# A change to a kernel

A Trainium2 kernel in raw Bass. Each change is traced through the code before it is run; then its result is given, and at the end why.

## The kernel

This version passes the check below. Parts that the changes do not touch are left out, as marked.

~~~python
from contextlib import ExitStack
import concourse.bass as bass
from concourse import mybir
F32 = mybir.dt.float32
F32R = mybir.dt.float32r
BF16 = mybir.dt.bfloat16
F16 = mybir.dt.float16
U32 = mybir.dt.uint32
U16 = mybir.dt.uint16
U8 = mybir.dt.uint8
ALU = mybir.AluOpType
ACT = mybir.ActivationFunctionType
AX_X = mybir.AxisListType.X
P = 128
B, S, E = 16, 64, 256
H = 16
D = E // H
F = 1024
TILES = B * S // P
HALF = TILES // 2
HT = HALF * P
EC = E // P
HC = P // D
UNITS = TILES * EC
FC = F // P
BLOCK = 32
KB = P // BLOCK
LN_EPS = 1e-5
ACT_SCALE = 1024.0
MASKED = -1e30
OTHER_ROW = -2e30
# ... lines 32 to 44 stand in the diff
        add("stats", (n, t), "dve", 0.9, before)
        add("rstd", (n, t), "pool", 0.5, [("stats", (n, t))])
        reused = [("turn", (n, t - len(ring)))] if t >= len(ring) else []
        add("norm", (n, t), "dve", 0.35, [("rstd", (n, t))] + reused)
        last = ("low", (t,)) if n == LN3 else ("turn_copy", (n, t))
        add("turn", (n, t), "pe", 0.45, [("norm", (n, t))], [ln_bank(n, t)], last)
# ... lines 51 to 56 stand in the diff
            layer_norm(LN1, t, [])
            add("add_bo", (t,), "pool", 0.65, [("norm", (LN1, t))])
# ... lines 59 to 67 stand in the diff
            add("v_own", (h, pair), "dve", 0.8, [("v_copy", (h, pair)), ("prepare", ())])
        add("v_move", (h,), "sp", 2.5, [("v_copy", (h, 1))] + ([("v_spread", (0,))] if h else []))
        add("v_spread", (h,), "act", 1.0, [("v_move", (h,)), ("prepare", ())])
    add("prepare", (), "pool", 9.0, [("rstd", (LN1, HALF - 1))])
    add("qk_bias", (), "dve", 0.4, [("stats", (LN1, 1))])
# ... lines 73 to 79 stand in the diff
        add("exp", (u,), "act", 0.55, [("centre", (u,))])
        add("sum", (u,), "dve", 0.95, [("exp", (u,))])
        add("normalise", (u,), "pool", 1.05, [("sum", (u,))])
# ... lines 83 to 92 left out
        reused = [("x_prob_T", (t - 2,))] if t >= 2 else [("x_table", ())]
# ... lines 94 to 103 left out
    for m in (UP, DOWN):
# ... lines 105 to 108 left out
        parts = 2 if m == UP else 1
        for j in range(parts):
            add("scale_T", (m, j), "pe", 0.45, [("binade", (m,))], [6], ("scale_copy", (m, j)))
            add("scale_copy", (m, j), "act", 0.5, [("scale_T", (m, j))])
        for s in range(4):
# ... lines 114 to 138 stand in the diff
    table = stages()
    names = {}
    for name, at in table:
# ... lines 142 to 146 left out
    for key, (_, _, after, _, _) in table.items():
# ... lines 148 to 156 left out
    ended, bank_reader, free_at = {}, {}, {}
    left = {key: len(after) for key, (_, _, after, _, _) in table.items()}
    ready = {key for key in table if not left[key]}
    order = []
    while ready:
# ... lines 162 to 168 stand in the diff
        engine = table[first][0]
        limit = starts[first] + patience
        key = max((k for k in starts if table[k][0] == engine and starts[k] <= limit), key=lambda k: way[k])
        _, us, _, banks, read_by = table[key]
# ... lines 173 to 185 left out
def decoder_layer(nc, x, ctx, ctx_by_feature, ctx_mask, Wq_T, bq, Wk_T, bk, Wv_T, bv, Wo_T, bo, W_up, W_up_T,
                  b_up, W_down, W_down_T, b_down, ident_heads, alibi, block_of_row, out):
    order = schedule()
    with ExitStack() as stack:
        def sb(name, shape, dt=F32):
            return stack.enter_context(nc.sbuf_tensor(name, shape, dt))
        def sem(name):
            return stack.enter_context(nc.semaphore(name))
        x_sb = sb("x_sb", [P, TILES, E])
# ... lines 195 to 204 left out
        b_up_sb = sb("b_up_sb", [P, FC])
        bo_all = sb("bo_all", [P, E])
        b_down_all = sb("b_down_all", [P, E])
        mask_u8 = sb("mask_u8", [P, TILES, S], U8)
        x_mask = sb("x_mask", [P, TILES, P], BF16)
        valid = sb("valid", [P, TILES])
        stats = sb("stats", [P, 3, TILES, 6])
        mean_var = sb("mean_var", [P, 3, TILES, 2])
        var_eps = sb("var_eps", [P, 3, TILES])
        rstd = sb("rstd", [P, 3, TILES])
        minus_half = sb("minus_half", [P, 1])
        xn = sb("xn", [P, 6, E])
        xn_T = sb("xn_T", [P, TILES, E])
# ... lines 218 to 224 stand in the diff
        rows_f = s_sb[0:BLOCK, 0:2, :].rearrange("p r n -> p (r n)")
        s_max = sb("s_max", [P, UNITS, HC])
        s_sum = sb("s_sum", [P, UNITS, HC])
# ... lines 228 to 237 left out
        raw = sb("raw", [P, 2 * F])
        amax = sb("amax", [P, 2, 64])
# ... lines 240 to 251 stand in the diff
        w_loaded = [sem(f"w_loaded{m}") for m in range(4)]
        bqk_loaded = sem("bqk_loaded")
        b_up_loaded = sem("b_up_loaded")
        rows_loaded = sem("rows_loaded")
        bias_loaded = sem("bias_loaded")
        mask_loaded = sem("mask_loaded")
        alibi_loaded = sem("alibi_loaded")
        ctx_loaded = sem("ctx_loaded")
        raw_loaded = sem("raw_loaded")
# ... lines 261 to 267 left out
        var_ready = [sem(f"var_ready{i}") for i in range(3)]
        rstd_ready = [sem(f"rstd_ready{i}") for i in range(3)]
        xn_ready = [sem(f"xn_ready{i}") for i in range(3)]
        xn_turned = [sem(f"xn_turned{i}") for i in range(3)]
        xn_copied = [sem(f"xn_copied{i}") for i in range(3)]
# ... lines 273 to 279 stand in the diff
        scores_ready, scores_added = sem("scores_ready"), sem("scores_added")
        max_ready, centred = sem("max_ready"), sem("centred")
        exp_ready, inv_ready = sem("exp_ready"), sem("inv_ready")
        probs_ready = sem("probs_ready")
        probs_turned, probs_copied = sem("probs_turned"), sem("probs_copied")
        pv_ready, pv_copied = sem("pv_ready"), sem("pv_copied")
        bo_added, b_down_added = sem("bo_added"), sem("b_down_added")
        out_proj_ready, x1_ready = sem("out_proj_ready"), sem("x1_ready")
        x_scores_ready, x_scores_masked = sem("x_scores_ready"), sem("x_scores_masked")
        x_max_ready, x_exp_ready = sem("x_max_ready"), sem("x_exp_ready")
        x_probs_turned, x_probs_copied = sem("x_probs_turned"), sem("x_probs_copied")
        x_read_ready, x2_ready, x_scale_ready = sem("x_read_ready"), sem("x2_ready"), sem("x_scale_ready")
        amax_ready = sem("amax_ready")
        binade_ready = sem("binade_ready")
        scale_turned, scale_copied = sem("scale_turned"), sem("scale_copied")
        scale_spread, scale_ready = sem("scale_spread"), sem("scale_ready")
        quantised = sem("quantised")
# ... lines 297 to 303 stand in the diff
        raw_down = raw[:, :].rearrange("p (c n) -> p c n", c=FC)
        v2_rows = v2[:, :, :, :, :].rearrange("p (t b) g j d -> p t b g j d", b=2)
        block = stack.enter_context(nc.Block())
        def load_x_wait(eng, t):
# ... lines 308 to 326 stand in the diff
                    sp.wait_ge(v_copied, 2 * (h + 1))
                    if h == 1:
# ... lines 329 to 342 stand in the diff
                        sp.wait_ge(amax_ready, 8)
                        sp.dma_start(raw_down, W_down.rearrange("(c p) n -> p c n", p=P)).then_inc(raw_loaded, 16)
                if stage == "store":
                    t, = at
                    sp.wait_ge(final_ready, t + 1)
                    sp.dma_start(out_tiles[t], x_sb[:, t, :]).then_inc(stored, 16)
            sp.wait_ge(stored, 16 * TILES)
# ... lines 350 to 363 stand in the diff
                pool.wait_ge(rows_loaded, 16)
                pool.tensor_copy(rows[:, :], rows_f).then_inc(rows_ready, 1)
            def add_bo(t):
                pool.wait_ge(bias_loaded, 32)
# ... lines 368 to 377 stand in the diff
                    prepare()
                if stage == "add_bo":
                    add_bo(*at)
                if stage == "add_down":
                    t, = at
                    pool.wait_ge(xn_ready[LN3], t + 1)
                    pool.tensor_tensor(x_sb[:, t, :], x_sb[:, t, :], b_down_all[:, :], ALU.add).then_inc(
# ... lines 385 to 398 left out
        def _(act):
# ... lines 400 to 405 left out
            for stage, at in order:
                if stage == "turn_copy":
# ... lines 408 to 410 left out
                    if n == LN3:
                        act.activation(xn_T16[:, t, 0:E], b[:, 0:E], ACT.Copy, scale=ACT_SCALE).then_inc(
                            xn_copied[n], 1)
                    else:
                        act.activation(xn_T[:, t, :], b[:, 0:E], ACT.Copy).then_inc(xn_copied[n], 1)
                if stage == "q_copy":
                    h, c = at
                    act.wait_ge(qk_bias_ready, 2 + EC)
# ... lines 419 to 430 stand in the diff
                if stage == "v_copy":
                    h, pair = at
# ... lines 433 to 442 stand in the diff
                    act.wait_ge(v2_zeroed, 1)
                    act.wait_ge(v_loaded[h], 32)
                    for b in range(2):
                        j = 1 - b
                        act.activation(v2_rows[j * S:(j + 1) * S, h * HALF:(h + 1) * HALF, b, :, j, :],
                                       v_moved[j * S:(j + 1) * S, :, :].rearrange("p t (g d) -> p t g d", d=D),
                                       ACT.Copy).then_inc(v2_moved, 1)
# ... lines 450 to 471 left out
                if stage == "x_prob_copy":
# ... lines 473 to 476 left out
                    act.activation(xp_T[:, t % 2, :], bank[6][:, 0:P], ACT.Copy).then_inc(x_probs_copied, 1)
                if stage == "scale_copy":
# ... lines 479 to 482 left out
                    act.activation(scale_T[0:n_blocks, first:first + width], bank[6][0:n_blocks, 0:width],
                                   ACT.Copy, scale=0.25).then_inc(scale_copied, 1)
# ... lines 485 to 502 stand in the diff
            def step(instruction):
                steps[0] += 1
                instruction.then_inc(dve_step, 1)
                dve.wait_ge(dve_step, steps[0])
            def qk_bias():
                dve.wait_ge(bqk_loaded, 48)
                dve.wait_ge(const_loaded, 16)
                dve.tensor_scalar(bq_scaled[:, :], bqkv[:, 0, :], D ** -0.5, None, ALU.mult).then_inc(qk_bias_ready, 1)
                for c in range(EC):
                    dve.tensor_scalar(bk_masked[:, c, :], head_mask, bqkv[:, 1, c:c + 1], None,
# ... lines 513 to 542 stand in the diff
                if stage == "stats":
# ... lines 544 to 546 left out
                    elif n == LN2:
                        dve.wait_ge(x1_ready, t + 1)
# ... lines 549 to 557 stand in the diff
                    ring = XN_RING[n]
                    if t >= len(ring):
                        dve.wait_ge(xn_turned[n], t - len(ring) + 1)
                    dve.tensor_scalar(xn[:, ring[t % len(ring)], :], x_sb[:, t, :], mean_var[:, n, t, 0:1],
                                      rstd[:, n, t:t + 1], ALU.subtract, ALU.mult).then_inc(xn_ready[n], 1)
                if stage == "low":
                    t, = at
                    dve.wait_ge(xn_copied[LN3], t + 1)
# ... lines 566 to 580 stand in the diff
                    dve.wait_ge(v_copied, 2 * h + pair + 1)
                    for b in range(2):
                        own = slice(b * S, (b + 1) * S)
                        t = h * HALF + 2 * pair
                        dst = v2_rows[own, t:t + 2, b, :, b, :]
                        dve.tensor_copy(dst, bank[v_bank(h, pair)][own, :].rearrange(
                            "p (t g j d) -> p t g j d", t=2, j=2, d=D)[:, :, :, b, :]).then_inc(v2_own, 1)
# ... lines 588 to 652 left out
                if stage == "binade":
                    m, = at
                    dve.wait_ge(amax_ready, 4 * m + 4)
                    step(dve.tensor_scalar(amax_floor[:, m, :], amax[:, m, :], 1e-30, None, ALU.max))
# ... lines 657 to 691 stand in the diff
                                            ident)
                    last.then_inc(xn_turned[n], 1)
                if stage in ("q", "k"):
                    h, c = at
                    m = WQ if stage == "q" else WK
# ... lines 697 to 705 stand in the diff
                    last.then_inc(q_ready if stage == "q" else k_ready, 1)
                if stage == "v":
# ... lines 708 to 714 stand in the diff
                                             xn_T[:, HALF * h + 2 * pair + j, i * P:(i + 1) * P], w_T[:, WV, i, :],
                                             start=(i == 0), stop=(i == EC - 1))
                    last.then_inc(v_ready, 1)
                if stage == "scores":
                    u, = at
# ... lines 720 to 727 stand in the diff
                                         k2[:, c, :, tok], start=True, stop=True)
                    last.then_inc(scores_ready, 1)
# ... lines 730 to 736 stand in the diff
                if stage == "pv":
                    u, = at
                    t, c = divmod(u, EC)
# ... lines 740 to 746 stand in the diff
                            last = pe.matmul(dst[g * 32:(g + 1) * 32, b * S:(b + 1) * S],
                                             v2[:, 2 * t + b, pair, :, :].rearrange("p j d -> p (j d)"),
                                             p_T[:, u % 2, g, b * S:(b + 1) * S], start=True, stop=True,
                                             skip_group_check=True)
                    last.then_inc(pv_ready, 1)
                if stage == "out_proj":
# ... lines 753 to 759 stand in the diff
                    last.then_inc(out_proj_ready, 1)
                if stage == "x_scores":
# ... lines 762 to 768 stand in the diff
                    last.then_inc(x_scores_ready, 1)
# ... lines 770 to 787 stand in the diff
                        last = pe.transpose(dst[0:n_blocks, i * P:(i + 1) * P],
                                            binade[:, m, n * n_blocks:(n + 1) * n_blocks], ident)
                    last.then_inc(scale_turned, 1)
                if stage == "spread":
# ... lines 792 to 798 stand in the diff
                                         scale_T[0:EC * KB, part * 512:(part + 1) * 512], start=True, stop=True)
                    else:
                        for i in range(2):
                            c = 2 * s + i
                            last = pe.matmul(dst[:, i * E:(i + 1) * E], rows[:, c * P:(c + 1) * P],
                                             scale_T[:, F:F + E], start=True, stop=True)
# ... lines 805 to 840 stand in the diff
    return 6
def qk_bank(kind, h, c):
    if h == 0:
        return (0 if kind == "q" else 2) + c
    return 5 if kind == "q" else 7
def v_bank(h, pair):
    return 5 if h == 1 or pair == 0 else 7
# ... lines 848 to 867 left out
    row = np.arange(P)
# ... lines 869 to 874 left out
    bias = -slopes[:, None, None] * np.abs(k - q).astype(np.float32)[None]
    bias = np.where(k > q, np.float32(MASKED), bias)
    alibi = np.ascontiguousarray(bias.transpose(1, 0, 2).reshape(S, H * S).astype(np.float32))
    weight_row = np.arange(FC * P)
    block_of_row = (weight_row[None, :] // BLOCK == np.arange(FC * KB)[:, None]).astype(np.float32)
# ... lines 880 to 895 left out
~~~

## The check

Each version is built for the chip and then run in the instruction-level simulator with its race detector on. The run must end, and the outputs must be finite and agree with the reference within bounds. A version can fail by a data race, a semaphore race, a deadlock, NaN or inf, wrong values, a read of memory that it has not written, or a refusal by the build. The simulator fills memory that was never written with NaN and refuses most reads of bytes that still belong to an earlier tile.

## Change 1, to the kernel above

~~~diff
--- before.py
+++ after.py
@@ -32,13 +32,18 @@
 ROUNDER = 96.0
 EXPONENT16 = 0x7F80
 S_RING = 5
-H_RING = 3
+GT = 2
+GROUPS = TILES // GT
+GN = GT * P
+GELU_RING = 4
+H_RING = 5
 LN1, LN2, LN3 = range(3)
 UP, DOWN = range(2)
 WQ, WK, WV, WO = range(4)
 def stages():
     table = {}
     def add(name, at, engine, us, after=(), banks=(), read_by=None):
+        read_by = [read_by] if isinstance(read_by, tuple) else list(read_by or [])
         table[(name, at)] = (engine, us, list(after), tuple(banks), read_by)
     def layer_norm(n, t, before):
         ring = XN_RING[n]
@@ -51,6 +56,7 @@
         add("turn_copy", (n, t), "act", 0.35, [("turn", (n, t))])
         if n == LN3:
             add("low", (t,), "dve", 0.4, [("turn_copy", (n, t))])
+    keys = {}
     for h in range(2):
         tiles = range(h * HALF, (h + 1) * HALF)
         for t in tiles:
@@ -59,9 +65,15 @@
         turned = [("turn_copy", (LN1, t)) for t in tiles]
         for c in range(EC):
             add("q", (h, c), "pe", 1.75, turned, [qk_bank("q", h, c)], ("q_copy", (h, c)))
-            add("q_copy", (h, c), "act", 0.6, [("q", (h, c))])
-            add("k", (h, c), "pe", 1.75, turned, [qk_bank("k", h, c)], ("k_copy", (h, c)))
-            add("k_copy", (h, c), K_ENGINE[h, c], 5.2, [("k", (h, c))])
+            add("q_copy", (h, c), "act", 0.6, [("q", (h, c)), ("qk_bias", ())])
+            copies = [("k_copy", (h, c))] * (K_HEADS[h, c] > 0) + [("k_rest", (h, c))] * (K_HEADS[h, c] < HC)
+            add("k", (h, c), "pe", 1.75, turned, [qk_bank("k", h, c)], ("k_flat", (h, c)))
+            add("k_flat", (h, c), "act", 0.5, [("k", (h, c))] + (keys[0, c] if h else []))
+            if K_HEADS[h, c] > 0:
+                add("k_copy", (h, c), "act", 0.6 * K_HEADS[h, c], [("k_flat", (h, c)), ("qk_bias", ())])
+            if K_HEADS[h, c] < HC:
+                add("k_rest", (h, c), "dve", 0.36 * (HC - K_HEADS[h, c]), [("k_flat", (h, c)), ("qk_bias", ())])
+            keys[h, c] = copies
         for pair in range(2):
             add("v", (h, pair), "pe", 1.75, turned[:2 * pair + 2], [v_bank(h, pair)], ("v_own", (h, pair)))
             add("v_copy", (h, pair), "act", 0.8, [("v", (h, pair))] + ([("v_move", (0,))] if h else []))
@@ -73,7 +85,7 @@
     for u in range(UNITS):
         t, c = divmod(u, EC)
         h = t // HALF
-        add("scores", (u,), "pe", 1.75, [("q_copy", (h, c)), ("k_copy", (h, c))], [u % 2], ("add_max", (u,)))
+        add("scores", (u,), "pe", 1.75, [("q_copy", (h, c))] + keys[h, c], [u % 2], ("add_max", (u,)))
         reused = [("prob_T", (u - S_RING,))] if u >= S_RING else [("prepare", ())]
         add("add_max", (u,), "dve", 1.4, [("scores", (u,))] + reused)
         add("centre", (u,), "pool", 1.05, [("add_max", (u,))])
@@ -114,25 +126,29 @@
             i = 4 * m + s
             add("spread", (i,), "pe", 0.25, [("scale_copy", (m, parts - 1)), ("prepare", ())], [7],
                 ("spread_copy", (i,)))
-            add("spread_copy", (i,), "act", 0.5, [("spread", (i,))] + ([("quant", (i - 1,))] if i else []))
-            add("quant", (i,), "dve", 3.4, [("spread_copy", (i,)), ("reload", (2 * m,)), ("q", (1, 1)), ("k", (1, 1))])
+            reused = [("quant", (i // 2 - 2,))] if i >= 4 else []
+            add("spread_copy", (i,), "act", 0.5, [("spread", (i,))] + reused)
+        for s in range(2):
+            j = 2 * m + s
+            add("quant", (j,), "dve", 4.8, [("spread_copy", (2 * j + 1,)), ("reload", (2 * m,)), ("q", (1, 1)), ("k", (1, 1))] +
+                keys[1, 0] + keys[1, 1])
     add("reload", (0,), "sp", 5.0, [("amax", (UP, 3))])
-    add("reload", (1,), "sp", 5.0, [("quant", (3,))])
+    add("reload", (1,), "sp", 5.0, [("quant", (1,))])
     add("reload", (2,), "sp", 5.0, [("amax", (DOWN, 3))])
-    for h in range(2):
+    for g in range(GROUPS):
+        tiles = range(g * GT, (g + 1) * GT)
         for f in range(FC):
-            i = FC * h + f
-            lows = [("low", (t,)) for t in range(h * HALF, (h + 1) * HALF)]
-            add("up", (i,), "pe", 0.9, lows + [("quant", (3,))], [i % 2], ("gelu", (i,)))
-            add("gelu", (i,), "act", 0.6, [("up", (i,))] + ([("split", (i - 2,))] if i >= 2 else []))
-            reused = [("down", (i - H_RING,))] if i >= H_RING else []
-            add("split", (i,), "dve", 1.1, [("gelu", (i,))] + reused)
-            free = []
-            if f == 0:
-                free = [("final", (HALF - 1,))] if h else [("prob_copy", (UNITS - 2,)), ("prob_copy", (UNITS - 1,))]
-            add("down", (i,), "pe", 0.9, [("split", (i,)), ("quant", (7,))] + free)
-        for t in range(h * HALF, (h + 1) * HALF):
-            add("final", (t,), "dve", 0.4, [("down", (FC * h + FC - 1,)), ("add_down", (t,))])
+            i = FC * g + f
+            lows = [("low", (t,)) for t in tiles]
+            add("up", (i,), "pe", 0.45, lows + [("quant", (1,))], [i % 2], ("gelu", (i,)))
+            reused = [("split", (i - GELU_RING,))] if i >= GELU_RING else []
+            reused += [("down", (i - H_RING,))] if i >= H_RING else []
+            add("gelu", (i,), "act", 0.75, [("up", (i,)), ("quant", (3,))] + reused)
+            add("split", (i,), "dve", 0.4, [("gelu", (i,))])
+            banks = [2 + g % 2] if f == 0 else []
+            add("down", (i,), "pe", 0.45, [("split", (i,))], banks, ("final", (tiles[-1],)))
+        for t in tiles:
+            add("final", (t,), "dve", 0.4, [("down", (FC * g + FC - 1,)), ("add_down", (t,))])
             add("store", (t,), "sp", 1.0, [("final", (t,))])
     return table
 def schedule(hop=0.15, patience=0.3):
@@ -162,7 +178,7 @@
         starts = {}
         for key in ready:
             engine, _, after, banks, _ = table[key]
-            readers = [bank_reader[b] for b in banks if b in bank_reader]
+            readers = [r for b in banks for r in bank_reader.get(b, [])]
             if all(r in ended for r in readers):
                 starts[key] = max([free_at.get(engine, 0.0)] + [ended[o] + hop for o in after + readers])
         first = min(starts, key=lambda k: (starts[k], -way[k]))
@@ -218,7 +234,7 @@
         xn_T16 = xn_T[:, :, :].bitcast(F16)
         q_T = sb("q_T", [P, EC, B * S])
         k2 = sb("k2", [P, EC, HC, B * S])
-        v_out = sb("v_out", [P, HALF, 2, P])
+        v_out = sb("v_out", [P, HALF, P])
         v_moved = sb("v_moved", [P, HALF, P])
         v2 = sb("v2", [P, B, H // 2, 2, D])
         s_sb = sb("s_sb", [P, S_RING, HC * S])
@@ -240,12 +256,15 @@
         amax_floor = sb("amax_floor", [P, 2, 64])
         binade = sb("binade", [P, 2, 64])
         scale_T = sb("scale_T", [BLOCK, F + E], BF16)
-        q_scale, q_code, q_x, q_big, q_sum = [sb(f"q_{n}", [P, 512], BF16) for n in ("scale", "code", "x", "big", "sum")]
         w_up_q = w_T[:, WQ:WK + 1, :, :].rearrange("p m c e -> p m (c e)").bitcast(BF16)
         w_down_q = sb("w_down_q", [P, FC, E], F32R)
-        h_sb = k2[:, 0, 0:2, 0:HT]
-        h_hi = sb("h_hi", [P, H_RING, HT], F32R)
-        h_lo = sb("h_lo", [P, H_RING, HT], F32R)
+        h_sb = sb("h_sb", [P, GELU_RING, GN])
+        h_hi = sb("h_hi", [P, H_RING, GN], F32R)
+        h_lo = sb("h_lo", [P, H_RING, GN], F32R)
+        k_flat = h_sb[:, :, :].rearrange("p (c r) n -> p c (r n)", c=EC)
+        q_scale = sb("q_scale", [P, 2, 1024], BF16)
+        q_big = sb("q_big", [P, 1024], BF16)
+        q_x, q_code = [h_sb[:, 2 * i:2 * i + 2, :].rearrange("p r n -> p (r n)").bitcast(BF16) for i in range(2)]
         bank = [stack.enter_context(nc.psum_tensor(f"bank{i}", [P, 512], F32)) for i in range(8)]
         x_loaded = [sem(f"x_loaded{i}") for i in range(HALF + 1)]
         const_loaded = sem("const_loaded")
@@ -273,7 +292,9 @@
         xn_low_ready = sem("xn_low_ready")
         q_ready, q_copied = sem("q_ready"), sem("q_copied")
         k_ready = sem("k_ready")
+        k_flat_ready = [sem(f"k_flat_ready{c}") for c in range(EC)]
         k2_ready = [sem(f"k2_ready{c}") for c in range(EC)]
+        k2_rest_ready = [sem(f"k2_rest_ready{c}") for c in range(EC)]
         v_ready, v_copied = sem("v_ready"), sem("v_copied")
         v_loaded = [sem(f"v_loaded{h}") for h in range(2)]
         v2_own, v2_moved = sem("v2_own"), sem("v2_moved")
@@ -297,7 +318,7 @@
         up_ready, gelu_ready = sem("up_ready"), sem("gelu_ready")
         split_ready, down_ready = sem("split_ready"), sem("down_ready")
         final_ready, stored = sem("final_ready"), sem("stored")
-        dve_step = sem("dve_step")
+        dve_step, pool_step = sem("dve_step"), sem("pool_step")
         x_tiles = x.rearrange("(t b) s e -> t (b s) e", b=2)
         out_tiles = out.rearrange("(t b) s e -> t (b s) e", b=2)
         raw_up = raw[:, :].rearrange("p (c n) -> p c n", c=EC)
@@ -308,19 +329,31 @@
             eng.wait_ge(x_loaded[min(t, HALF)], 16)
         def half_tokens(h, c):
             return xn_T[:, h * HALF:(h + 1) * HALF, c * P:(c + 1) * P]
+        def keys_copied(h, c):
+            mine = [(k2_ready[c], sum(K_HEADS[i, c] > 0 for i in range(h + 1)))] if K_HEADS[h, c] > 0 else []
+            rest = sum(K_HEADS[i, c] < HC for i in range(h + 1))
+            return mine + ([(k2_rest_ready[c], rest)] if K_HEADS[h, c] < HC else [])
         @block.sync
         def _(sp):
             for t in range(HALF):
                 sp.dma_start(x_sb[:, t, :], x_tiles[t]).then_inc(x_loaded[t], 16)
             sp.dma_start(x_sb[:, HALF:TILES, :], x_tiles[HALF:TILES].rearrange("t p e -> p t e")).then_inc(
                 x_loaded[HALF], 16)
+            sp.dma_start(raw[:, :].rearrange("p (c k) -> p c k", c=FC),
+                         W_up_T.rearrange("(c p) k -> p c k", p=P)).then_inc(raw_loaded, 16)
+            sp.dma_start(rows_f, block_of_row).then_inc(rows_loaded, 16)
             for b in range(2):
                 sp.dma_start(alibi_sb[b * S:(b + 1) * S, :, :], alibi.rearrange("q (c n) -> q c n", c=EC)).then_inc(
                     alibi_loaded, 16)
-            sp.dma_start(raw[:, :].rearrange("p (c k) -> p c k", c=FC),
-                         W_up_T.rearrange("(c p) k -> p c k", p=P)).then_inc(raw_loaded, 16)
+            for row, everywhere in ((bo, bo_all), (b_down, b_down_all)):
+                sp.dma_start(everywhere[:, :], row.unsqueeze(0).broadcast_to([P, E])).then_inc(bias_loaded, 16)
+            for b in range(2):
+                sp.dma_start(mask_u8[b * S:(b + 1) * S, :, :],
+                             ctx_mask.rearrange("(t b) s -> b t s", b=2)[b].unsqueeze(0).broadcast_to([S, TILES, S])
+                             ).then_inc(mask_loaded, 16)
             sp.dma_start(ctx_T[:, :, :, :], ctx_by_feature).then_inc(ctx_loaded, 16)
             sp.dma_start(ctx_sb[:, :, :], ctx.rearrange("(t b) s e -> (b s) t e", b=2)).then_inc(ctx_loaded, 16)
+            sp.dma_start(b_up_sb[:, :], b_up).then_inc(b_up_loaded, 16)
             for stage, at in order:
                 if stage == "v_move":
                     h = at[0]
@@ -329,14 +362,14 @@
                         sp.wait_ge(v2_moved, 2)
                     for b in range(2):
                         sp.dma_start(v_moved[(1 - b) * S:(2 - b) * S, :, :],
-                                     v_out[b * S:(b + 1) * S, :, 1 - b, :]).then_inc(v_loaded[h], 16)
+                                     v_out[b * S:(b + 1) * S, :, :]).then_inc(v_loaded[h], 16)
                 if stage == "reload":
                     n, = at
                     if n == 0:
                         sp.wait_ge(amax_ready, 4)
                         sp.dma_start(raw_up, W_up.rearrange("(c p) n -> p c n", p=P)).then_inc(raw_loaded, 16)
                     if n == 1:
-                        sp.wait_ge(quantised, 4)
+                        sp.wait_ge(quantised, 2)
                         sp.dma_start(raw[:, :].rearrange("p (c k) -> p c k", c=EC),
                                      W_down_T.rearrange("(c p) k -> p c k", p=P)).then_inc(raw_loaded, 16)
                     if n == 2:
@@ -350,14 +383,6 @@
         @block.gpsimd
         def _(pool):
             pool.memset(minus_half[:, :], -0.5).then_inc(half_set, 1)
-            for b in range(2):
-                pool.dma_start(mask_u8[b * S:(b + 1) * S, :, :],
-                               ctx_mask.rearrange("(t b) s -> b t s", b=2)[b].unsqueeze(0).broadcast_to([S, TILES, S])
-                               ).then_inc(mask_loaded, 16)
-            for row, everywhere in ((bo, bo_all), (b_down, b_down_all)):
-                pool.dma_start(everywhere[:, :], row.unsqueeze(0).broadcast_to([P, E])).then_inc(bias_loaded, 16)
-            pool.dma_start(b_up_sb[:, :], b_up).then_inc(b_up_loaded, 16)
-            pool.dma_start(rows_f, block_of_row).then_inc(rows_loaded, 16)
             def prepare():
                 pool.memset(v2[:, :, :, :, :], 0.0).then_inc(v2_zeroed, 1)
                 pool.memset(x_mask[:, :, :], OTHER_ROW).then_inc(x_mask_filled, 1)
@@ -368,10 +393,15 @@
                 pool.wait_ge(xn_ready[LN1], t + 1)
                 pool.tensor_tensor(x_sb[:, t, :], x_sb[:, t, :], bo_all[:, :], ALU.add).then_inc(bo_added, 1)
             pool.wait_ge(half_set, 1)
+            steps = 0
             for stage, at in order:
                 if stage == "rstd":
                     n, t = at
                     pool.wait_ge(var_ready[n], t + 1)
+                    pool.tensor_scalar(var_eps[:, n, t:t + 1], mean_var[:, n, t, 1:2], LN_EPS, None,
+                                       ALU.add).then_inc(pool_step, 1)
+                    steps += 1
+                    pool.wait_ge(pool_step, steps)
                     pool.tensor_tensor(rstd[:, n, t:t + 1], var_eps[:, n, t:t + 1], minus_half[:, :],
                                        ALU.pow).then_inc(rstd_ready[n], 1)
                 if stage == "prepare":
@@ -419,12 +449,20 @@
                     act.wait_ge(q_ready, EC * h + c + 1)
                     act.activation(q_T[:, c, h * HT:(h + 1) * HT], bank[qk_bank("q", h, c)][:, :], ACT.Identity,
                                    bias=bq_scaled[:, c:c + 1], scale=D ** -0.5).then_inc(q_copied, 1)
-                if stage == "k_copy" and K_ENGINE[at] == "act":
+                if stage == "k_flat":
+                    h, c = at
+                    act.wait_ge(k_ready, EC * h + c + 1)
+                    if h:
+                        for copied, value in keys_copied(0, c):
+                            act.wait_ge(copied, value)
+                    act.activation(k_flat[:, c, :], bank[qk_bank("k", h, c)][:, :], ACT.Copy).then_inc(
+                        k_flat_ready[c], 1)
+                if stage == "k_copy":
                     h, c = at
                     act.wait_ge(qk_bias_ready, 2 + EC)
-                    act.wait_ge(k_ready, EC * h + c + 1)
-                    for head in range(HC):
-                        last = act.activation(k2[:, c, head, h * HT:(h + 1) * HT], bank[qk_bank("k", h, c)][:, :],
+                    act.wait_ge(k_flat_ready[c], h + 1)
+                    for head in range(K_HEADS[at]):
+                        last = act.activation(k2[:, c, head, h * HT:(h + 1) * HT], k_flat[:, c, :],
                                               ACT.Identity, bias=bk_masked[:, c, head:head + 1],
                                               scale=head_mask[:, head:head + 1])
                     last.then_inc(k2_ready[c], 1)
@@ -433,10 +471,11 @@
                     act.wait_ge(v_ready, 2 * h + pair + 1)
                     if h == 1 and pair == 0:
                         act.wait_ge(v_loaded[0], 32)
-                    for i in range(2):
-                        last = act.activation(v_out[:, 2 * pair + i, :, :].rearrange("p j (g d) -> p g j d", d=D),
-                                              bank[v_bank(h, pair)][:, i * E:(i + 1) * E].rearrange(
-                                                  "p (g j d) -> p g j d", j=2, d=D), ACT.Copy)
+                    for b in range(2):
+                        last = act.activation(
+                            v_out[b * S:(b + 1) * S, 2 * pair:2 * pair + 2, :].rearrange("p t (g d) -> p t g d", d=D),
+                            bank[v_bank(h, pair)][b * S:(b + 1) * S, :].rearrange(
+                                "p (t g j d) -> p t g j d", t=2, j=2, d=D)[:, :, :, 1 - b, :], ACT.Copy)
                     last.then_inc(v_copied, 1)
                 if stage == "v_spread":
                     h, = at
@@ -485,18 +524,23 @@
                 if stage == "spread_copy":
                     i, = at
                     act.wait_ge(scale_spread, i + 1)
-                    if i >= 1:
-                        act.wait_ge(quantised, i)
-                    act.activation(q_scale[:, :], bank[7][:, :], ACT.Copy).then_inc(scale_ready, 1)
+                    if i >= 4:
+                        act.wait_ge(quantised, i // 2 - 1)
+                    act.activation(q_scale[:, i // 2 % 2, i % 2 * 512:(i % 2 + 1) * 512], bank[7][:, :],
+                                   ACT.Copy).then_inc(scale_ready, 1)
                 if stage == "gelu":
                     i, = at
                     f = i % FC
                     act.wait_ge(b_up_loaded, 16)
                     act.wait_ge(up_ready, i + 1)
-                    if i >= 2:
-                        act.wait_ge(split_ready, i - 1)
-                    act.activation(h_sb[:, i % 2, :], bank[i % 2][:, :], ACT.Gelu_apprx_tanh,
-                                   bias=b_up_sb[:, f:f + 1], scale=1.0 / ACT_SCALE).then_inc(gelu_ready, 1)
+                    act.wait_ge(quantised, 4)
+                    if i >= H_RING:
+                        act.wait_ge(down_ready, i - H_RING + 1)
+                    if i >= GELU_RING:
+                        act.wait_ge(split_ready, i - GELU_RING + 1)
+                    for dst in (h_hi[:, i % H_RING, :], h_sb[:, i % GELU_RING, :]):
+                        act.activation(dst, bank[i % 2][:, 0:GN], ACT.Gelu_apprx_tanh, bias=b_up_sb[:, f:f + 1],
+                                       scale=1.0 / ACT_SCALE).then_inc(gelu_ready, 1)
         @block.vector
         def _(dve):
             steps = [0]
@@ -513,30 +557,49 @@
                                       ALU.mult).then_inc(qk_bias_ready, 1)
                 dve.memset(valid[:, :], 0.0).then_inc(qk_bias_ready, 1)
             def quantise(m, s):
-                lo = 512 * s
+                def turn(instruction):
+                    steps[0] += 1
+                    instruction.then_inc(dve_step, 1)
+                    dve.wait_ge(dve_step, steps[0] - 1)
+                parts = [slice(0, 512), slice(512, 1024)]
+                scale = q_scale[:, s, :]
+                words = raw[:, 1024 * s:1024 * (s + 1)].bitcast(U16).rearrange("p (n w) -> p n w", w=2)
                 dve.wait_ge(raw_loaded, 16 * (2 * m + 2))
-                words = raw[:, lo:lo + 512].bitcast(U16).rearrange("p (n w) -> p n w", w=2)
-                dve.tensor_scalar(q_x[:, :].bitcast(U16), words[:, :, 1], 0xFFFE, 1, ALU.bitwise_and, ALU.bitwise_or)
-                dve.wait_ge(scale_ready, 4 * m + s + 1)
-                step(dve.tensor_scalar(q_code[:, :].bitcast(U16), q_scale[:, :].bitcast(U16), -1.0,
-                                       float(254 << 7), ALU.mult, ALU.add))
-                step(dve.tensor_tensor(q_x[:, :], q_x[:, :], q_code[:, :], ALU.mult))
-                step(dve.tensor_scalar(q_code[:, :].bitcast(U16), q_x[:, :].bitcast(U16), EXPONENT16, None,
-                                       ALU.bitwise_and))
-                step(dve.tensor_scalar(q_big[:, :], q_code[:, :], 1.0, ROUNDER, ALU.max, ALU.mult))
-                step(dve.tensor_tensor(q_sum[:, :], q_x[:, :], q_big[:, :], ALU.add))
-                step(dve.tensor_tensor(q_code[:, :], q_sum[:, :], q_big[:, :], ALU.subtract))
-                step(dve.tensor_scalar(q_sum[:, :], q_code[:, :], 6.0, -6.0, ALU.min, ALU.max))
+                dve.wait_ge(dve_step, steps[0])
+                if m or s:
+                    dve.wait_ge(quantised, 2 * m + s)
+                else:
+                    for c in range(EC):
+                        for copied, value in keys_copied(1, c):
+                            dve.wait_ge(copied, value)
+                for n in parts:
+                    turn(dve.tensor_scalar(q_x[:, n].bitcast(U16), words[:, n, 1], 0xFFFE, 1, ALU.bitwise_and,
+                                           ALU.bitwise_or))
+                dve.wait_ge(scale_ready, 4 * m + 2 * s + 2)
+                for n in parts:
+                    turn(dve.tensor_scalar(q_code[:, n].bitcast(U16), scale[:, n].bitcast(U16), -1.0,
+                                           float(254 << 7), ALU.mult, ALU.add))
+                for n in parts:
+                    turn(dve.tensor_tensor(q_x[:, n], q_x[:, n], q_code[:, n], ALU.mult))
+                for n in parts:
+                    turn(dve.tensor_scalar(q_code[:, n].bitcast(U16), q_x[:, n].bitcast(U16), EXPONENT16, None,
+                                           ALU.bitwise_and))
+                for n in parts:
+                    turn(dve.tensor_scalar(q_big[:, n], q_code[:, n], 1.0, ROUNDER, ALU.max, ALU.mult))
+                for n in parts:
+                    turn(dve.tensor_tensor(q_x[:, n], q_x[:, n], q_big[:, n], ALU.add))
+                for n in parts:
+                    turn(dve.tensor_tensor(q_code[:, n], q_x[:, n], q_big[:, n], ALU.subtract))
+                for n in parts:
+                    turn(dve.tensor_scalar(q_x[:, n], q_code[:, n], 6.0, -6.0, ALU.min, ALU.max))
+                dve.wait_ge(dve_step, steps[0])
                 if m == UP:
                     dve.wait_ge(q_ready, 2 * EC)
                     dve.wait_ge(k_ready, 2 * EC)
-                    dve.tensor_tensor(w_up_q[:, s // 2, (s % 2) * 512:(s % 2 + 1) * 512], q_sum[:, :], q_scale[:, :],
-                                      ALU.mult).then_inc(quantised, 1)
+                    dve.tensor_tensor(w_up_q[:, s, :], q_x[:, :], scale, ALU.mult).then_inc(quantised, 1)
                 else:
-                    dve.tensor_tensor(w_down_q[:, 2 * s:2 * s + 2, :],
-                                      q_sum[:, :].rearrange("p (c n) -> p c n", c=2),
-                                      q_scale[:, :].rearrange("p (c n) -> p c n", c=2),
-                                      ALU.mult).then_inc(quantised, 1)
+                    dve.tensor_tensor(w_down_q[:, 4 * s:4 * s + 4, :], q_x[:, :].rearrange("p (c n) -> p c n", c=4),
+                                      scale.rearrange("p (c n) -> p c n", c=4), ALU.mult).then_inc(quantised, 1)
             for stage, at in order:
                 if stage == "qk_bias":
                     qk_bias()
@@ -549,9 +612,7 @@
                     else:
                         dve.wait_ge(x2_ready, t + 1)
                     step(dve.bn_stats(stats[:, n, t, :], x_sb[:, t, :]))
-                    step(dve.bn_aggr(mean_var[:, n, t, :], stats[:, n, t, :]))
-                    dve.tensor_scalar(var_eps[:, n, t:t + 1], mean_var[:, n, t, 1:2], LN_EPS, None,
-                                      ALU.add).then_inc(var_ready[n], 1)
+                    dve.bn_aggr(mean_var[:, n, t, :], stats[:, n, t, :]).then_inc(var_ready[n], 1)
                 if stage == "norm":
                     n, t = at
                     dve.wait_ge(rstd_ready[n], t + 1)
@@ -566,15 +627,15 @@
                     dve.scalar_tensor_tensor(out=xn_T16[:, t, E:2 * E], in0=bank[ln_bank(LN3, t)][:, 0:E],
                                              scalar=ACT_SCALE, in1=xn_T16[:, t, 0:E], op0=ALU.mult,
                                              op1=ALU.subtract).then_inc(xn_low_ready, 1)
-                if stage == "k_copy" and K_ENGINE[at] == "dve":
+                if stage == "k_rest":
                     h, c = at
                     dve.wait_ge(qk_bias_ready, 2 + EC)
-                    dve.wait_ge(k_ready, EC * h + c + 1)
-                    for head in range(HC):
-                        last = dve.tensor_scalar(k2[:, c, head, h * HT:(h + 1) * HT], bank[qk_bank("k", h, c)][:, :],
+                    dve.wait_ge(k_flat_ready[c], h + 1)
+                    for head in range(K_HEADS[at], HC):
+                        last = dve.tensor_scalar(k2[:, c, head, h * HT:(h + 1) * HT], k_flat[:, c, :],
                                                  head_mask[:, head:head + 1], bk_masked[:, c, head:head + 1],
                                                  ALU.mult, ALU.add)
-                    last.then_inc(k2_ready[c], 1)
+                    last.then_inc(k2_rest_ready[c], 1)
                 if stage == "v_own":
                     h, pair = at
                     dve.wait_ge(v2_zeroed, 1)
@@ -657,35 +718,33 @@
                     dve.tensor_scalar(binade[:, m, :].bitcast(U32), amax_floor[:, m, :].bitcast(U32),
                                       0x7F800000, None, ALU.bitwise_and).then_inc(binade_ready, 1)
                 if stage == "quant":
-                    quantise(*divmod(at[0], 4))
+                    quantise(*divmod(at[0], 2))
                 if stage == "split":
                     i, = at
-                    dve.wait_ge(gelu_ready, i + 1)
-                    if i >= H_RING:
-                        dve.wait_ge(down_ready, i - H_RING + 1)
-                    hi, lo = h_hi[:, i % H_RING, :], h_lo[:, i % H_RING, :]
-                    step(dve.tensor_copy(hi, h_sb[:, i % 2, :]))
-                    dve.tensor_tensor(lo, h_sb[:, i % 2, :], hi.bitcast(F32), ALU.subtract).then_inc(split_ready, 1)
+                    dve.wait_ge(gelu_ready, 2 * i + 2)
+                    dve.tensor_tensor(h_lo[:, i % H_RING, :], h_sb[:, i % GELU_RING, :],
+                                      h_hi[:, i % H_RING, :].bitcast(F32), ALU.subtract).then_inc(split_ready, 1)
                 if stage == "final":
                     t, = at
-                    dve.wait_ge(down_ready, FC * (t // HALF + 1))
+                    g = t // GT
+                    dve.wait_ge(down_ready, FC * (g + 1))
                     dve.wait_ge(b_down_added, t + 1)
-                    dve.tensor_tensor(x_sb[:, t, :], bank[2 + t % HALF // 2][:, (t % 2) * E:(t % 2 + 1) * E],
+                    dve.tensor_tensor(x_sb[:, t, :], bank[2 + g % 2][:, (t % GT) * E:(t % GT + 1) * E],
                                       x_sb[:, t, :], ALU.add).then_inc(final_ready, 1)
         @block.tensor
         def _(pe):
             read_by = {}
-            def claim(b, reader_done, value):
-                if b in read_by:
-                    pe.wait_ge(*read_by[b])
-                read_by[b] = (reader_done, value)
+            def claim(b, *readers_done):
+                for reader_done, value in read_by.get(b, ()):
+                    pe.wait_ge(reader_done, value)
+                read_by[b] = readers_done
                 return bank[b]
             pe.wait_ge(const_loaded, 16)
             for stage, at in order:
                 if stage == "turn":
                     n, t = at
                     pe.wait_ge(xn_ready[n], t + 1)
-                    dst = claim(ln_bank(n, t), *((xn_low_ready if n == LN3 else xn_copied[n]), t + 1))
+                    dst = claim(ln_bank(n, t), ((xn_low_ready if n == LN3 else xn_copied[n]), t + 1))
                     ring = XN_RING[n]
                     for c in range(EC):
                         last = pe.transpose(dst[:, c * P:(c + 1) * P], xn[:, ring[t % len(ring)], c * P:(c + 1) * P],
@@ -697,9 +756,9 @@
                     pe.wait_ge(w_loaded[m], 16)
                     pe.wait_ge(xn_copied[LN1], HALF * (h + 1))
                     if stage == "q":
-                        dst = claim(qk_bank("q", h, c), q_copied, EC * h + c + 1)
+                        dst = claim(qk_bank("q", h, c), (q_copied, EC * h + c + 1))
                     else:
-                        dst = claim(qk_bank("k", h, c), k2_ready[c], h + 1)
+                        dst = claim(qk_bank("k", h, c), (k_flat_ready[c], h + 1))
                     for i in range(EC):
                         last = pe.matmul(dst[:, :], w_T[:, m, i, c * P:(c + 1) * P], half_tokens(h, i),
                                          start=(i == 0), stop=(i == EC - 1))
@@ -708,7 +767,7 @@
                     h, pair = at
                     pe.wait_ge(w_loaded[WV], 16)
                     pe.wait_ge(xn_copied[LN1], HALF * h + 2 * pair + 2)
-                    dst = claim(v_bank(h, pair), v2_own, 2 * (2 * h + pair + 1))
+                    dst = claim(v_bank(h, pair), (v2_own, 2 * (2 * h + pair + 1)))
                     for j in range(2):
                         for i in range(EC):
                             last = pe.matmul(dst[:, j * E:(j + 1) * E],
@@ -720,8 +779,9 @@
                     t, c = divmod(u, EC)
                     h = t // HALF
                     pe.wait_ge(q_copied, EC * h + c + 1)
-                    pe.wait_ge(k2_ready[c], h + 1)
-                    dst = claim(u % 2, scores_added, u + 1)
+                    for copied, value in keys_copied(h, c):
+                        pe.wait_ge(copied, value)
+                    dst = claim(u % 2, (scores_added, u + 1))
                     for b in range(2):
                         tok = slice(t * P + b * S, t * P + (b + 1) * S)
                         last = pe.matmul(dst[b * S:(b + 1) * S, :].rearrange("p (h k) -> p h k", h=HC), q_T[:, c, tok],
@@ -730,7 +790,7 @@
                 if stage == "prob_T":
                     u, = at
                     pe.wait_ge(probs_ready, u + 1)
-                    dst = claim(2 + u % 2, probs_copied, u + 1)
+                    dst = claim(2 + u % 2, (probs_copied, u + 1))
                     for g in range(4):
                         last = pe.transpose(dst[:, g * P:(g + 1) * P], s_sb[:, u % S_RING, g * P:(g + 1) * P], ident)
                     last.then_inc(probs_turned, 1)
@@ -740,7 +800,7 @@
                     pe.wait_ge(v2_own, 4 * (t // HALF + 1))
                     pe.wait_ge(v2_moved, 2 * (t // HALF + 1))
                     pe.wait_ge(probs_copied, u + 1)
-                    dst = claim(4, pv_copied, u + 1)
+                    dst = claim(4, (pv_copied, u + 1))
                     for b in range(2):
                         for g in range(4):
                             pair = c * 4 + g
@@ -753,7 +813,7 @@
                     t, = at
                     pe.wait_ge(w_loaded[WO], 16)
                     pe.wait_ge(pv_copied, EC * (t + 1))
-                    dst = claim(5, x1_ready, t + 1)
+                    dst = claim(5, (x1_ready, t + 1))
                     for c in range(EC):
                         last = pe.matmul(dst[:, 0:E], attn_T[:, c, t * P:(t + 1) * P], w_T[:, WO, c, :],
                                          start=(c == 0), stop=(c == EC - 1))
@@ -762,7 +822,7 @@
                     t, = at
                     pe.wait_ge(xn_copied[LN2], t + 1)
                     pe.wait_ge(ctx_loaded, 32)
-                    dst = claim(7, x_scores_masked, t + 1)
+                    dst = claim(7, (x_scores_masked, t + 1))
                     for c in range(EC):
                         last = pe.matmul(dst[:, 0:P], xn_T[:, t, c * P:(c + 1) * P], ctx_T[:, t, c, :],
                                          start=(c == 0), stop=(c == EC - 1))
@@ -770,18 +830,18 @@
                 if stage == "x_prob_T":
                     t, = at
                     pe.wait_ge(x_exp_ready, t + 1)
-                    dst = claim(6, x_probs_copied, t + 1)
+                    dst = claim(6, (x_probs_copied, t + 1))
                     pe.transpose(dst[:, 0:P], xs_sb[:, t % 2, :], ident).then_inc(x_probs_turned, 1)
                 if stage == "x_read":
                     t, = at
                     pe.wait_ge(x_probs_copied, t + 1)
-                    dst = claim(5, x2_ready, t + 1)
+                    dst = claim(5, (x2_ready, t + 1))
                     pe.matmul(dst[:, 0:E], xp_T[:, t % 2, :], ctx_sb[:, t, :], start=True, stop=True).then_inc(
                         x_read_ready, 1)
                 if stage == "scale_T":
                     m, j = at
                     pe.wait_ge(binade_ready, m + 1)
-                    dst = claim(6, scale_copied, 2 * m + j + 1)
+                    dst = claim(6, (scale_copied, 2 * m + j + 1))
                     n_blocks, count = (EC * KB, 4) if m == UP else (FC * KB, 2)
                     for i in range(count):
                         n = 4 * j + i
@@ -792,7 +852,7 @@
                     m, s = divmod(at[0], 4)
                     pe.wait_ge(rows_ready, 1)
                     pe.wait_ge(scale_copied, 3 if m == DOWN else 2)
-                    dst = claim(7, scale_ready, 4 * m + s + 1)
+                    dst = claim(7, (scale_ready, 4 * m + s + 1))
                     if m == UP:
                         c, part = divmod(s, 2)
                         last = pe.matmul(dst[:, :], rows[0:EC * KB, c * P:(c + 1) * P],
@@ -805,36 +865,35 @@
                     last.then_inc(scale_spread, 1)
                 if stage == "up":
                     i, = at
-                    h, f = divmod(i, FC)
-                    pe.wait_ge(quantised, 4)
-                    pe.wait_ge(xn_low_ready, HALF * (h + 1))
-                    dst = claim(i % 2, gelu_ready, i + 1)
+                    g, f = divmod(i, FC)
+                    pe.wait_ge(quantised, 2)
+                    pe.wait_ge(xn_low_ready, GT * (g + 1))
+                    dst = claim(i % 2, (gelu_ready, 2 * i + 2))
                     k = 0
                     for c in range(EC):
                         for part in range(2):
                             at16 = part * E + c * P
-                            last = pe.matmul(dst[:, :], w_up_q[:, c, f * P:(f + 1) * P],
-                                             xn_T16[:, h * HALF:(h + 1) * HALF, at16:at16 + P],
+                            last = pe.matmul(dst[:, 0:GN], w_up_q[:, c, f * P:(f + 1) * P],
+                                             xn_T16[:, g * GT:(g + 1) * GT, at16:at16 + P],
                                              start=(k == 0), stop=(k == 3))
                             k += 1
                     last.then_inc(up_ready, 1)
                 if stage == "down":
                     i, = at
-                    h, f = divmod(i, FC)
-                    pe.wait_ge(quantised, 8)
+                    g, f = divmod(i, FC)
+                    pe.wait_ge(quantised, 4)
                     pe.wait_ge(split_ready, i + 1)
                     if f == 0:
-                        for b in range(2):
-                            claim(2 + b, final_ready, HALF * h + 2 * b + 2)
-                    for t in range(HALF):
-                        dst = bank[2 + t // 2][:, (t % 2) * E:(t % 2 + 1) * E]
+                        claim(2 + g % 2, (final_ready, GT * (g + 1)))
+                    for t in range(GT):
+                        dst = bank[2 + g % 2][:, t * E:(t + 1) * E]
                         for part, src in enumerate((h_hi, h_lo)):
                             last = pe.matmul(dst, src[:, i % H_RING, t * P:(t + 1) * P], w_down_q[:, f, :],
-                                             start=(f == 0 and part == 0 and t % 2 == 0),
+                                             start=(f == 0 and part == 0 and t == 0),
                                              stop=(f == FC - 1 and part == 1), skip_group_check=True)
                     last.then_inc(down_ready, 1)
 XN_RING = {LN1: (0, 1), LN2: (2, 3), LN3: (4, 5)}
-K_ENGINE = {(0, 0): "act", (0, 1): "dve", (1, 0): "act", (1, 1): "act"}
+K_HEADS = {(0, 0): 3, (0, 1): 3, (1, 0): 4, (1, 1): 4}
 def ln_bank(n, t):
     if n == LN1:
         return t if t < HALF else 6
~~~

### Trace

1. Hunks in order.
- Constants: GT=2, GROUPS=4, GN=256, GELU_RING=4, H_RING 3→5; `read_by` becomes a list.
- Stages: `k_flat`, `k_copy`, `k_rest`; `quant` goes 8→4; `up`/`gelu`/`split`/`down` become 32 steps over 4 groups; `down` lists bank 2 + g%2.
- Buffers: `v_out` loses an axis; `h_sb` is its own [P,4,256], viewed as `k_flat`, `q_x`, `q_code`; `q_scale` and `q_big` are resized.
- Semaphores: `k_flat_ready`, `k2_rest_ready`, `pool_step`.
- Mask, bias, `b_up` and `rows_f` DMAs move from Pool to SP.
- `var_eps` moves from DVE to Pool.
- ACT, DVE and PE bodies follow; `claim` takes tuples.

2. Views of `h_sb`. Is any size wrong? Four slots of 256 fp32 regroup to [P,2,512] for `k_flat`, one half of tokens per c. `q_x` is slots 0-1, 512 fp32 = 1024 bf16; `q_code` is slots 2-3. So `k_flat[:,0]` shares bytes with `q_x` and `k_flat[:,1]` with `q_code`, and the gelu ring covers both. Three lifetimes need ordering.

3. K copies. HC=8. `K_HEADS` is 3 or 4, so ACT writes heads 0..2 (or 0..3) and DVE writes the rest, with no gap. `k_flat(0,0)` brings `k_flat_ready[0]` to 1; both copiers wait h+1=1. `k_flat(1,0)` overwrites only after `keys_copied(0,0)`: `k2_ready[0]`>=1 and `k2_rest_ready[0]`>=1. Each increment rides the last of several instructions on a queue the Trainium skill's PSUM page calls strict FIFO. Second half: both reach 2, and scores waits for both at h+1. The PSUM bank now has ACT as its only reader, and PE's claim waits `(k_flat_ready[c], h + 1)`. Bias reads wait `qk_bias_ready` 2+EC, matching 1+EC+1 increments. Ordered.

4. From `k_flat` to `q_x`. `quantise(0,0)` waits `keys_copied(1,c)` for c=0,1, values 2 and 2, before its first `turn`. The schedule lists `keys[1,0] + keys[1,1]`, so DVE's own `k_rest` stands earlier in its queue. This lifetime is separated.

5. The `turn` pipeline. After instruction k it waits for k-1. With two parts, the next operation on part 0 depends on the instruction two back: op 3 on part 0 is issued after op 2 part 1 with a wait covering op 2 part 0. In-place `q_x` add reads and writes the same part. Op 7 writes `q_code` after op 5 read it, several instructions back; op 8 writes `q_x` part 0 after op 7 part 0 finished. A full `dve.wait_ge(dve_step, steps[0])` precedes the multiply across both parts. Next call: `quantised` >= 1, 2, 3 covers the previous multiply's read of `q_x`. One engine alone increments `dve_step`, in order.

6. Scales and words. Spread i fills `q_scale[:, i//2%2]`, half i%2. For j=0 i is 0,1; for j=2, i=4,5 goes to slot 0 again after `quantised` >= 1; i=6,7 after 2. `quantise(m,s)` waits 4m+2s+2 = 2, 4, 6, 8. UP: raw columns 1024s are feature chunk c=s, and spread gives c,part = divmod(i,2): they match, into `w_up_q[:, s, :]`, 1024 bf16 wide. DOWN: four chunks of 256, two spreads of two chunks each. `raw_loaded` waits 32 and 64 against four loads in order; reload 1 waits `quantised` 2, both UP parts.

7. Gelu ring. Trip 0 waits `quantised` 4, so the last reads of `q_x` are over before `h_sb` slot 0 is written. Trip 5 (`h_hi` slot 0) waits `down_ready` 1 and `split_ready` 2, i.e. down 0 and split 1; slot 5%4=1 was last used by 1. Trip 31 waits `down_ready` 27 (step 26, slot 1) and `split_ready` 28 (step 27, slot 3). `split` lost its own down wait for `h_lo`; its `gelu_ready` 2i+2 follows ACT's down wait, so that order is inherited. Both Gelu results come from one bank; the bank is released at 2i+2. `h_hi` is declared F32R, so the ACT write rounds and `h_lo` takes the remainder. Consistent.

8. Down and final. g=0 uses bank 2, g=1 bank 3, g=2 claims bank 2 after `final_ready` 2, g=3 after 4. `start` is set only for f=0, part 0, t=0; by the PSUM page it clears the whole bank's bits, so t=1 overwrites first, then adds. Final waits FC*(g+1)=8..32 and reads column block t%2. Widths agree: `dst[:, 0:GN]`, two tiles of 128.

9. Early groups against attention. The explicit `prob_copy` dependency is gone; can `prob_T` slip between down f=0 and f=7? The scheduler holds a bank until its readers ended, here `final` of the group's last tile, and `claim` makes PE wait. The stage line for `prob_T` is left out. A cycle is conceivable in principle: a scores step holding bank 0 whose `add_max` needs a `prob_T` that waits for bank 2, while `up` wants bank 0. It needs group 0's down to start with several attention units pending; down needs `quant(3)`, the end of the whole quantising chain. The printed lines do not show that happening; left as a small risk.

10. V path. `v_copy` b takes rows 64b.., column group j=1-b, shape t=2, g=8, d=16, into `v_out[rows, 2pair:2pair+2, :]`. `v_move` sends rows b to rows 1-b whole, the same data as before. `v_own` on DVE waits `v_copied`, so ACT and DVE do not meet in that bank.

11. Pool variance. `bn_aggr` increments `var_ready`; Pool adds eps, waits `pool_step` with its own count, then takes the power. `norm` reads `mean_var` behind `rstd_ready`, which follows `bn_aggr`. SBUF operands only.

12. DMAs on SP. Does one cast? The DMA page allows casts only from GpSimd. `block_of_row` is float32 like `rows_f`; the mask's host dtype is in left-out lines, though `mask_u8` suggests bytes. Counts 16, 32 and 32 are unchanged, and `rows_f` is still consumed behind `rows_loaded` 16.

13. Space: `q_*` -5 KiB, `v_out` -2, hi/lo -2, `h_sb` +4, `q_scale`/`q_big` +6: about +1 KiB per partition. The total cannot be formed with lines left out.

14. Weighing. No certain fault was met. The riskiest new access is gelu's write into `h_sb` over `q_x` and `k_flat`, closed by `act.wait_ge(quantised, 4)` together with the `keys_copied(1, c)` waits in `quantise`. Remaining doubts are the scheduler's bank cycle, the mask dtype and space. A pass is expected.

Verdict before the run: it passes the check (chance of passing: 80 in 100).

### Result

The version passed the check.

## Why change 1 passed

A near version failed with a data race:

~~~text
PsumBankConflict: PSUM bank conflict (core 0): Activation READ(bank2) and the earlier DVE READ(bank2) both use PSUM bank 2, partitions 0-31, and nothing orders them: the earlier instruction is DVE instruction #34 and engine Activation is only synchronized with DVE instructions through #30.
[cut]
~~~

From that version to this one (the hunks that bear on the fault; 4 others are left out):

~~~diff
--- before.py
+++ after.py
@@ -68,9 +68,10 @@
             add("q_copy", (h, c), "act", 0.6, [("q", (h, c)), ("qk_bias", ())])
             copies = [("k_copy", (h, c))] * (K_HEADS[h, c] > 0) + [("k_rest", (h, c))] * (K_HEADS[h, c] < HC)
-            add("k", (h, c), "pe", 1.75, turned, [qk_bank("k", h, c)], copies)
+            add("k", (h, c), "pe", 1.75, turned, [qk_bank("k", h, c)], ("k_flat", (h, c)))
+            add("k_flat", (h, c), "act", 0.5, [("k", (h, c))] + (keys[0, c] if h else []))
             if K_HEADS[h, c] > 0:
-                add("k_copy", (h, c), "act", 0.66 * K_HEADS[h, c], [("k", (h, c)), ("qk_bias", ())])
+                add("k_copy", (h, c), "act", 0.6 * K_HEADS[h, c], [("k_flat", (h, c)), ("qk_bias", ())])
             if K_HEADS[h, c] < HC:
-                add("k_rest", (h, c), "dve", 0.73 * (HC - K_HEADS[h, c]), [("k", (h, c)), ("qk_bias", ())])
+                add("k_rest", (h, c), "dve", 0.36 * (HC - K_HEADS[h, c]), [("k_flat", (h, c)), ("qk_bias", ())])
             keys[h, c] = copies
         for pair in range(2):
@@ -260,4 +262,5 @@
         h_hi = sb("h_hi", [P, H_RING, GN], F32R)
         h_lo = sb("h_lo", [P, H_RING, GN], F32R)
+        k_flat = h_sb[:, :, :].rearrange("p (c r) n -> p c (r n)", c=EC)
         q_scale = sb("q_scale", [P, 2, 1024], BF16)
         q_big = sb("q_big", [P, 1024], BF16)
@@ -326,4 +330,8 @@
         def half_tokens(h, c):
             return xn_T[:, h * HALF:(h + 1) * HALF, c * P:(c + 1) * P]
+        def keys_copied(h, c):
+            mine = [(k2_ready[c], sum(K_HEADS[i, c] > 0 for i in range(h + 1)))] if K_HEADS[h, c] > 0 else []
+            rest = sum(K_HEADS[i, c] < HC for i in range(h + 1))
+            return mine + ([(k2_rest_ready[c], rest)] if K_HEADS[h, c] < HC else [])
         @block.sync
         def _(sp):
@@ -442,10 +450,18 @@
                     act.activation(q_T[:, c, h * HT:(h + 1) * HT], bank[qk_bank("q", h, c)][:, :], ACT.Identity,
                                    bias=bq_scaled[:, c:c + 1], scale=D ** -0.5).then_inc(q_copied, 1)
+                if stage == "k_flat":
+                    h, c = at
+                    act.wait_ge(k_ready, EC * h + c + 1)
+                    if h:
+                        for copied, value in keys_copied(0, c):
+                            act.wait_ge(copied, value)
+                    act.activation(k_flat[:, c, :], bank[qk_bank("k", h, c)][:, :], ACT.Copy).then_inc(
+                        k_flat_ready[c], 1)
                 if stage == "k_copy":
                     h, c = at
                     act.wait_ge(qk_bias_ready, 2 + EC)
-                    act.wait_ge(k_ready, EC * h + c + 1)
+                    act.wait_ge(k_flat_ready[c], h + 1)
                     for head in range(K_HEADS[at]):
-                        last = act.activation(k2[:, c, head, h * HT:(h + 1) * HT], bank[qk_bank("k", h, c)][:, :],
+                        last = act.activation(k2[:, c, head, h * HT:(h + 1) * HT], k_flat[:, c, :],
                                               ACT.Identity, bias=bk_masked[:, c, head:head + 1],
                                               scale=head_mask[:, head:head + 1])
@@ -611,7 +631,7 @@
                     h, c = at
                     dve.wait_ge(qk_bias_ready, 2 + EC)
-                    dve.wait_ge(k_ready, EC * h + c + 1)
+                    dve.wait_ge(k_flat_ready[c], h + 1)
                     for head in range(K_HEADS[at], HC):
-                        last = dve.tensor_scalar(k2[:, c, head, h * HT:(h + 1) * HT], bank[qk_bank("k", h, c)][:, :],
+                        last = dve.tensor_scalar(k2[:, c, head, h * HT:(h + 1) * HT], k_flat[:, c, :],
                                                  head_mask[:, head:head + 1], bk_masked[:, c, head:head + 1],
                                                  ALU.mult, ALU.add)
@@ -743,5 +759,5 @@
                         dst = claim(qk_bank("q", h, c), (q_copied, EC * h + c + 1))
                     else:
-                        dst = claim(qk_bank("k", h, c), *keys_copied(h, c))
+                        dst = claim(qk_bank("k", h, c), (k_flat_ready[c], h + 1))
                     for i in range(EC):
                         last = pe.matmul(dst[:, :], w_T[:, m, i, c * P:(c + 1) * P], half_tokens(h, i),
@@ -878,5 +894,5 @@
                     last.then_inc(down_ready, 1)
 XN_RING = {LN1: (0, 1), LN2: (2, 3), LN3: (4, 5)}
-K_HEADS = {(0, 0): 4, (0, 1): 5, (1, 0): 8, (1, 1): 8}
+K_HEADS = {(0, 0): 3, (0, 1): 3, (1, 0): 4, (1, 1): 4}
 def ln_bank(n, t):
     if n == LN1:
~~~

The easiest break is the bank that holds each K product. Eight masked head copies are split between ACT (`k_copy`) and DVE (`k_rest`). In the near version both took `bank[qk_bank("k", h, c)][:, :]` as input after the same `k_ready` wait, with no wait between them. `K_HEADS` gave DVE heads only at (0, 0) and (0, 1); `qk_bank("k", 0, 0)` is 2. The message reports Activation READ(bank2) against an earlier DVE READ(bank2) with nothing ordering them. The likely pair is `k_copy` and `k_rest` of (0, 0), since the message does not name stages.

The deciding rule stands in the message and in the Trainium skill's PSUM page: two engines on one bank and quadrant need an order, even when both only read.

Here one instruction alone reads the bank: `act.activation(k_flat[:, c, :], bank[qk_bank("k", h, c)][:, :], ACT.Copy)`. Both copiers then read `k_flat`, which is SBUF, after `k_flat_ready[c]` reaches `h + 1`. PE's claim releases the bank on `(k_flat_ready[c], h + 1)`. The second half cannot overwrite `k_flat` early, because ACT first waits on `keys_copied(0, c)`.

On a chip the PSUM page measures a ScalarE read beside a VectorE read of one bank and quadrant as `PSUM_COLLISION`; the near version there is not run.

The trace in hindsight. The forecast was right. Step 3 decided it: "The PSUM bank now has ACT as its only reader", which is the property the near version lacked. Step 14 ranked the reuse of `h_sb` as riskiest instead; steps 4 and 7 close that with the `keys_copied(1, c)` waits and `act.wait_ge(quantised, 4)`.

The recount agrees: gelu trip 31 waits 27 and 28, scale waits are 2, 4, 6, 8, and space grows by 1 KiB.

Step 9's bank cycle, step 12's mask dtype and step 13's total rested on left-out lines; the result settles all three for this build and simulator run. Step 7's claim that the F32R write rounds was not shown by a printed line; the run shows only values within bounds.

To carry over. When copies out of one PSUM bank and quadrant are split between ScalarE and VectorE, check that an order separates even their reads, or that one engine alone reads the bank into SBUF. Then check the waits that guard that SBUF buffer's reuse.
